# A change to a kernel

A Trainium2 kernel in Tile. Each change is traced through the code before it is run; then its result is given, and at the end why.

## The kernel

This version passes the check below.

~~~python
from contextlib import ExitStack
import concourse.bass as bass
import concourse.tile as tile
from concourse import mybir
from concourse.masks import make_identity
from concourse._compat import with_exitstack
F32 = mybir.dt.float32
U8 = mybir.dt.uint8
AF = mybir.ActivationFunctionType
ALU = mybir.AluOpType
AX = mybir.AxisListType
PSUM = bass.MemoryType.PSUM
P = 128
EPS = 1e-5
MASKED = 3.0e38
FLOOR = -1.0e38
TINY = 1.0e-30
@with_exitstack
def xattn_ffn_kernel(
    ctx: ExitStack,
    tc: tile.TileContext,
    x: bass.AP,
    ctxT: bass.AP,
    mask: bass.AP,
    pbias: bass.AP,
    lnw: bass.AP,
    wqT: bass.AP,
    wkT: bass.AP,
    wvT: bass.AP,
    woT: bass.AP,
    wgT: bass.AP,
    wuT: bass.AP,
    wdT: bass.AP,
    ag: bass.AP,
    au: bass.AP,
    ad: bass.AP,
    out: bass.AP,
):
    nc = tc.nc
    B, S, D = x.shape
    H = pbias.shape[0]
    INTER = wgT.shape[1]
    T = B * S
    DC = D // P
    GH = 4
    NG = H // GH
    GW = GH * P
    TH = T // 512
    NI = (INTER + P - 1) // P
    assert S == P and D == 512 and T == 1024
    HC = DC // 2
    HW = GW // 2
    ADD, SUB = ALU.add, ALU.subtract
    def pools(stack):
        def pool(name, bufs=1, **kw):
            return stack.enter_context(tc.tile_pool(name=name, bufs=bufs, **kw))
        return pool
    pool = pools(ctx)
    const = pool("const")
    dram = pool("dram", space=bass.MemoryType.DRAM)
    attn = ExitStack()
    pool = pools(attn)
    wpool = pool("wpool", 4)
    spool = pool("spool", 2)
    toks = pool("toks")
    acts = pool("acts", 19)
    work = pool("work", 2, side="right")
    small = pool("small", 4, side="right")
    ps = pool("psA", 2, space=PSUM)
    def load_w(name, src, eng=None):
        t = wpool.tile([P, DC, GW], F32, tag="w", name=name)
        (eng or nc.sync).dma_start(t, src.rearrange("(c p) n -> p c n", p=P))
        return t
    def load_kv(g):
        cols = bass.ts(g, GW)
        wk = load_w(f"wk{g}", wkT[:, cols], nc.scalar if g == 0 else None)
        return wk, load_w(f"wv{g}", wvT[:, cols])
    def load_q(g):
        return load_w(f"wq{g}", wqT[:, bass.ts(g, GW)])
    ctx_sb = toks.tile([P, DC + 3, T], F32, tag="ctx", name="ctx_sb")
    for cs in (slice(HC, DC), slice(0, HC)):
        for th in range(TH):
            nc.sync.dma_start(
                ctx_sb[:, cs, bass.ts(th, 512)],
                ctxT[cs.start * P : cs.stop * P, bass.ts(th, 512)].rearrange(
                    "(c p) t -> p c t", p=P
                ),
            )
    x_in = [acts.tile([P, 2, D], F32, tag="a", name=f"x_{i}") for i in range(B // 2)]
    parked = [dram.tile([P, D], F32, name=f"parked_{b}") for b in range(B)]
    for b in range(B):
        nc.gpsimd.dma_start(x_in[b // 2][:, b % 2, :], x[b])
    kv_w = {0: load_kv(0)}
    q_w = {0: load_q(0)}
    lnw_sb = const.tile([P, DC], F32, name="lnw_sb")
    nc.sync.dma_start(lnw_sb, lnw.rearrange("(c p) -> p c", p=P))
    mask_u8 = const.tile([P, B, S], U8, name="mask_u8")
    nc.sync.dma_start(mask_u8, mask.rearrange("b q k -> q b k"))
    ident = const.tile([P, P], F32, name="ident")
    make_identity(nc, ident)
    mneg = const.tile([P, B, S], F32, name="mneg")
    nc.vector.tensor_scalar(mneg, mask_u8, 1.0, MASKED, ALU.subtract, ALU.mult)
    ag_sb = const.tile([P, NI], F32, name="ag_sb")
    au_sb = const.tile([P, NI], F32, name="au_sb")
    ad_sb = const.tile([P, D], F32, name="ad_sb")
    def rstd_of(dst, src, scale):
        nc.vector.tensor_scalar(dst, src, scale, EPS, ALU.mult, ALU.add)
        nc.scalar.activation(dst, dst, AF.Sqrt)
        nc.vector.reciprocal(dst, dst)
    def moments(mv, b, st, src):
        nc.vector.bn_stats(st, src)
        nc.vector.bn_aggr(mv[:, b, :], st)
    def transposed(y, b, dst, scale, tp):
        for c in range(DC):
            nc.tensor.transpose(tp[:, c, :], y[:, bass.ts(c, P)], ident)
        cols = dst[:, :DC, bass.ts(b, S)]
        if scale is None:
            nc.vector.tensor_copy(cols, tp)
        else:
            nc.vector.tensor_tensor(
                cols, tp, scale.unsqueeze(2).to_broadcast([P, DC, P]), ALU.mult
            )
    hT = toks.tile([P, DC + 3, T], F32, tag="hT", name="hT")
    mv1 = const.tile([P, B, 2], F32, name="mv1")
    def norm1(b):
        st = small.tile([P, nc.vector.BN_STATS_DIM], F32, tag="st", name=f"st_{b}")
        xb = x_in[b // 2][:, b % 2, :]
        moments(mv1, b, st, xb)
        rs = small.tile([P, 1], F32, tag="rs", name=f"rs_{b}")
        rstd_of(rs, mv1[:, b, 1:2], 1.0)
        y = work.tile([P, D], F32, tag="s", name=f"y_{b}", bufs=4)
        nc.vector.tensor_scalar(
            y, xb, mv1[:, b, 0:1], rs, ALU.subtract, ALU.mult
        )
        nc.gpsimd.tensor_tensor(xb, xb, y, ALU.add)
        nc.gpsimd.dma_start(parked[b], xb)
        sq = work.tile([P, D], F32, tag="aT", name=f"sq_{b}")
        ss = small.tile([P, 1], F32, tag="ss", name=f"ss_{b}")
        nc.scalar.activation(sq, y, AF.Square, accum_out=ss)
        rr = small.tile([P, 1], F32, tag="rr", name=f"rr_{b}")
        rstd_of(rr, ss, 1.0 / D)
        hn = work.tile([P, D], F32, tag="pT", name=f"hn_{b}")
        nc.vector.tensor_scalar_mul(hn, y, rr)
        transposed(hn, b, hT, lnw_sb, ps.tile([P, DC, P], F32, tag="pt", name="tp"))
    def sums_a(eng, a11, a12, a21, a22, s1, s2, s4):
        eng.tensor_tensor(s1, a21, a22, ADD)
        eng.tensor_tensor(s2, s1, a11, SUB)
        eng.tensor_tensor(a21, a11, a21, SUB)
        eng.tensor_tensor(s4, a12, s2, SUB)
        return {1: a11, 2: a12, 3: s4, 4: a22, 5: s1, 6: s2, 7: a21}
    def sums_b(eng, b11, b12, b21, b22, t1, t2, t4):
        eng.tensor_tensor(t1, b12, b11, SUB)
        eng.tensor_tensor(t2, b22, t1, SUB)
        eng.tensor_tensor(b12, b22, b12, SUB)
        eng.tensor_tensor(t4, b21, t2, SUB)
        return {1: b11, 2: b21, 3: b22, 4: t4, 5: t1, 6: t2, 7: b12}
    def combine_rows(name, w):
        a11, a12 = w[:, :HC, :HW], w[:, HC:, :HW]
        a21, a22 = w[:, :HC, HW:], w[:, HC:, HW:]
        s = spool.tile([P, 3, HC, HW], F32, tag="S", name=f"S_{name}")
        s1, s2, s4 = s[:, 0], s[:, 1], s[:, 2]
        return sums_a(nc.gpsimd, a11, a12, a21, a22, s1, s2, s4)
    def combine_tokens(src):
        b11, b12 = src[:, :HC, :512], src[:, :HC, 512:]
        b21, b22 = src[:, HC:DC, :512], src[:, HC:DC, 512:]
        t1, t2, t4 = (
            src[:, DC + i, :].rearrange("p (c n) -> p c n", c=HC) for i in range(3)
        )
        return sums_b(nc.vector, b11, b12, b21, b22, t1, t2, t4)
    def seven(name, tiles, product, part):
        def bank(i):
            return [
                ps.tile([P, 512], F32, tag="mm", name=f"mm_{name}_{i}_{t}") for t in tiles
            ]
        m = bank(2)
        for t in tiles:
            product(2, t, m[t], True)
            nc.scalar.copy(part(1, 1, t), m[t])
            yield
        m = bank(1)
        for t in tiles:
            product(1, t, m[t], True)
            nc.vector.tensor_tensor(part(1, 1, t), part(1, 1, t), m[t], ADD)
            yield
        for i, r, c in ((6, 1, 2), (7, 2, 2), (4, 2, 1)):
            for t in tiles:
                product(i, t, m[t], False)
                nc.scalar.copy(part(r, c, t), m[t])
                yield
        m = bank(5)
        for i, r, c in ((5, 2, 2), (3, 1, 2)):
            for t in tiles:
                product(i, t, m[t], i == 5)
                nc.vector.tensor_tensor(part(r, c, t), part(r, c, t), m[t], ADD)
                yield
    def project_T(name, w, src, heads):
        for j in range(GH):
            heads.append(acts.tile([P, T], F32, tag="a", name=f"{name}_{j}"))
        def product(i, t, out, first):
            for c in range(HC):
                nc.tensor.matmul(
                    out, w[i][:, c, bass.ts(t, P)], src[i][:, c, :],
                    start=(first and c == 0), stop=(c == HC - 1), skip_group_check=True,
                )
        def part(r, c, t):
            return heads[2 * (r - 1) + t][:, bass.ts(c - 1, 512)]
        yield from seven(name, range(2), product, part)
    def project_V(name, w, src, pairs):
        for i in range(B // 2):
            pairs.append(acts.tile([P, 2, GW], F32, tag="a", name=f"{name}_{i}"))
        def product(i, t, out, first):
            for k in range(2):
                for c in range(HC):
                    nc.tensor.matmul(
                        out[:, bass.ts(k, HW)],
                        src[i][:, c, bass.ts(2 * t + k, S)], w[i][:, c, :],
                        start=(first and k == 0 and c == 0), stop=(c == HC - 1),
                        skip_group_check=True,
                    )
        def part(r, c, t):
            return pairs[2 * (c - 1) + t][:, :, bass.ts(r - 1, HW)]
        yield from seven(name, range(2), product, part)
    def probabilities(g, b, qT, kT, pb):
        cols = bass.ts(b, S)
        n = f"{g}_{b}"
        s = work.tile([P, GH, S], F32, tag="s", name=f"s_{n}", bufs=4)
        nc.gpsimd.tensor_tensor(
            s, pb, mneg[:, b : b + 1, :].to_broadcast([P, GH, S]), ALU.add
        )
        sc = ps.tile([P, GH, S], F32, tag="sc", name=f"sc_{n}")
        for j in range(GH):
            nc.tensor.matmul(
                sc[:, j, :], qT[:, j, bass.ts(b % 2, S)], kT[j][:, cols], start=True, stop=True
            )
        nc.vector.tensor_tensor(s, sc, s, ALU.add)
        mx = small.tile([P, GH], F32, tag="mx", name=f"mx_{n}")
        nc.vector.tensor_reduce(mx, s, AX.X, ALU.max)
        nmx = small.tile([P, GH], F32, tag="nmx", name=f"nmx_{n}")
        nc.vector.tensor_scalar(nmx, mx, FLOOR, -1.0, ALU.max, ALU.mult)
        sm = small.tile([P, GH], F32, tag="sm", name=f"sm_{n}")
        for j in range(GH):
            nc.scalar.activation(
                s[:, j, :], s[:, j, :], AF.Exp,
                bias=nmx[:, j : j + 1], accum_out=sm[:, j : j + 1],
            )
        ri = small.tile([P, GH], F32, tag="ri", name=f"ri_{n}")
        nc.vector.tensor_scalar_max(ri, sm, TINY)
        nc.vector.reciprocal(ri, ri)
        nc.vector.tensor_tensor(
            s, s, ri.unsqueeze(2).to_broadcast([P, GH, S]), ALU.mult
        )
        return s
    def transpose_p(g, b, p):
        n = f"{g}_{b}"
        pt = ps.tile([P, GH, S], F32, tag="pt", name=f"pt_{n}")
        for j in range(GH):
            nc.tensor.transpose(pt[:, j, :], p[:, j, :], ident)
        pT = work.tile([P, GH, S], F32, tag="pT", name=f"pT_{n}")
        nc.scalar.copy(pT, pt)
        return pT
    att = [
        [dram.tile([P, 2, GH, S], F32, name=f"att_{g}_{i}") for i in range(B // 2)]
        for g in range(NG)
    ]
    def attend(g, b, pT, v):
        n = f"{g}_{b}"
        av = ps.tile([P, GH, S], F32, tag="av", name=f"av_{n}")
        for j in range(GH):
            nc.tensor.matmul(
                av[:, j, :], v[b // 2][:, b % 2, bass.ts(j, P)], pT[:, j, :],
                start=True, stop=True,
            )
        aT = work.tile([P, GH, S], F32, tag="aT", name=f"aT_{n}")
        nc.vector.tensor_copy(aT, av)
        nc.sync.dma_start(att[g][b // 2][:, b % 2], aT)
    pend = []
    def advance(lag):
        while len(pend) > lag:
            g, b, p, v = pend.pop(0)
            attend(g, b, transpose_p(g, b, p), v)
    def kv(g, out):
        wk, wv = kv_w.pop(g)
        kT, v = [], []
        out[g] = kT, v
        yield from project_T(f"k{g}", combine_rows(f"k{g}", wk), ctx_t, kT)
        yield from project_V(f"v{g}", combine_rows(f"v{g}", wv), ctx_t, v)
    queries = [dram.tile([P, GH, T], F32, name=f"queries_{g}") for g in range(NG)]
    ctx_t = combine_tokens(ctx_sb)
    kvs = {}
    for n, _ in enumerate(kv(0, kvs)):
        if n % 2 == 1 and n < 2 * B:
            norm1(n // 2)
    h_t = combine_tokens(hT)
    nf = INTER // P
    for t, src in ((ag_sb, ag), (au_sb, au)):
        nc.sync.dma_start(t[:, :nf], src[: nf * P].rearrange("(c p) -> p c", p=P))
        if INTER % P:
            nc.sync.dma_start(t[: INTER % P, nf : nf + 1], src[nf * P :].unsqueeze(1))
    nc.sync.dma_start(ad_sb, ad.partition_broadcast(P))
    for g in range(NG):
        if g + 1 < NG:
            q_w[g + 1] = load_q(g + 1)
        else:
            kv_w[1] = load_kv(1)
        heads = []
        for _ in project_T(f"q{g}", combine_rows(f"q{g}", q_w.pop(g)), h_t, heads):
            pass
        for j in range(GH):
            nc.sync.dma_start(queries[g][:, j, :], heads[j])
    def load_bias(g):
        pb = work.tile([P, GH, S], F32, tag="pb", name=f"pb{g}")
        nc.sync.dma_start(pb, pbias[g * GH : (g + 1) * GH].rearrange("h q k -> q h k"))
        return pb
    def load_queries(g, i):
        q = acts.tile([P, GH, 2 * S], F32, tag="a", name=f"q_{g}_{i}")
        nc.sync.dma_start(q, queries[g][:, :, bass.ts(i, 2 * S)])
        return q
    todo = [(g, i) for g in range(NG) for i in range(B // 2)]
    biases, ahead = {0: load_bias(0)}, {}
    for n in todo[:2]:
        ahead[n] = load_queries(*n)
    for g in range(NG):
        kT, v = kvs.pop(g)
        pb = biases.pop(g)
        if g + 1 < NG:
            biases[g + 1] = load_bias(g + 1)
        if g + 2 < NG:
            kv_w[g + 2] = load_kv(g + 2)
        products = kv(g + 1, kvs) if g + 1 < NG else iter(())
        for b in range(B):
            if b % 2 == 0:
                qT = ahead.pop((g, b // 2))
                at = todo.index((g, b // 2)) + 2
                if at < len(todo):
                    ahead[todo[at]] = load_queries(*todo[at])
            pend.append((g, b, probabilities(g, b, qT, kT, pb), v))
            advance(2)
            for _ in range(4 if b % 2 else 3):
                next(products, None)
    advance(0)
    attn.close()
    outp, ffn = ExitStack(), ExitStack()
    pool = pools(outp)
    wos = pool("wos", NG, reuse_waits="tile")
    ats = pool("ats", 5, reuse_waits="tile")
    keep = pools(ffn)("keep", side="right", reuse_waits="tile")
    work = pool("work3", 2, side="right", reuse_waits="tile")
    ps = pool("psO", 7, space=PSUM, reuse_waits="tile")
    h2T = keep.tile([P, DC, T], F32, name="h2T")
    x1 = keep.tile([P, B, D], F32, name="x1")
    for b in range(B):
        nc.sync.dma_start(x1[:, b, :], parked[b])
    mv2 = const.tile([P, B, 2], F32, name="mv2")
    rs2 = const.tile([P, B], F32, name="rs2")
    wo_t = []
    for g in range(NG):
        w = wos.tile([P, GH, D], F32, tag="w", name=f"wo{g}")
        nc.sync.dma_start(w, woT[bass.ts(g, GW), :].rearrange("(c p) n -> p c n", p=P))
        t = wos.tile([P, 3, HC, HW], F32, tag="T", name=f"T_o{g}")
        wo_t.append(sums_b(
            nc.gpsimd, w[:, :HC, :HW], w[:, :HC, HW:], w[:, HC:, :HW], w[:, HC:, HW:],
            t[:, 0], t[:, 1], t[:, 2],
        ))
    def attended(g, i):
        a = ats.tile([P, 2, GH, S], F32, tag="a", name=f"a_{g}_{i}")
        nc.sync.dma_start(a, att[g][i])
        s = ats.tile([P, 3, HC, S], F32, tag="S", name=f"S_a{g}_{i}")
        return sums_a(
            nc.vector, a[:, 0, :HC], a[:, 0, HC:], a[:, 1, :HC], a[:, 1, HC:],
            s[:, 0], s[:, 1], s[:, 2],
        )
    for i in range(B // 2):
        banks = [ps.tile([P, 2, HW], F32, tag="m", name=f"m{k}_{i}") for k in range(4)]
        m = {n: banks[k // 2][:, k % 2, :] for k, n in enumerate((1, 2, 6, 7, 4, 5, 3))}
        for g in range(NG):
            sa = attended(g, i)
            for k, n in enumerate((1, 2, 6, 7, 4, 5, 3)):
                for c in range(HC):
                    nc.tensor.matmul(
                        m[n], sa[n][:, c, :], wo_t[g][n][:, c, :],
                        start=(g == 0 and c == 0 and k % 2 == 0),
                        stop=(g == NG - 1 and c == HC - 1), skip_group_check=True,
                    )
        r1, r2 = x1[:, 2 * i, :], x1[:, 2 * i + 1, :]
        u = work.tile([P, 3, HW], F32, tag="u", name=f"u_{i}")
        nc.scalar.copy(u[:, 0], m[1])
        nc.vector.tensor_tensor(u[:, 1], u[:, 0], m[6], ADD)
        nc.vector.tensor_tensor(u[:, 2], u[:, 1], m[7], ADD)
        nc.vector.tensor_tensor(r1[:, :HW], r1[:, :HW], m[2], ADD)
        nc.gpsimd.tensor_tensor(r1[:, :HW], r1[:, :HW], u[:, 0], ADD)
        nc.vector.tensor_tensor(r1[:, HW:], r1[:, HW:], m[5], ADD)
        nc.vector.tensor_tensor(r1[:, HW:], r1[:, HW:], m[3], ADD)
        nc.gpsimd.tensor_tensor(r1[:, HW:], r1[:, HW:], u[:, 1], ADD)
        nc.vector.tensor_tensor(r2, r2, banks[2][:].rearrange("p a n -> p (a n)"), ADD)
        nc.vector.tensor_tensor(
            r2.rearrange("p (a n) -> p a n", a=2), r2.rearrange("p (a n) -> p a n", a=2),
            u[:, 2:3].to_broadcast([P, 2, HW]), ADD,
        )
        for b in (2 * i, 2 * i + 1):
            st = work.tile([P, nc.vector.BN_STATS_DIM], F32, tag="st", name=f"st2_{b}")
            moments(mv2, b, st, x1[:, b, :])
        pair = slice(2 * i, 2 * i + 2)
        rstd_of(rs2[:, pair], mv2[:, pair, 1], 1.0)
        for b in (2 * i, 2 * i + 1):
            y = work.tile([P, D], F32, tag="y", name=f"y2_{b}")
            nc.vector.tensor_scalar(
                y, x1[:, b, :], mv2[:, b, 0:1], rs2[:, b : b + 1], ALU.subtract, ALU.mult
            )
            transposed(
                y, b, h2T, None, ps.tile([P, DC, P], F32, tag="tp", name="tp2", bufs=1)
            )
    outp.close()
    pool = pools(ffn)
    fw = pool("fw", reuse_waits="tile")
    acts = pool("act", NI, reuse_waits="tile")
    work = pool("work4", 2, side="right", reuse_waits="tile")
    ps = pool("psF", 2, space=PSUM, reuse_waits="tile")
    NB = (INTER + GW - 1) // GW
    def load_gate_up(i):
        c0, n = i * GW, min(GW, INTER - i * GW)
        tiles = []
        for nm, src in (("wg", wgT), ("wu", wuT)):
            t = fw.tile([P, DC, GW], F32, tag="w", name=f"{nm}_{i}", bufs=4)
            nc.sync.dma_start(
                t[:, :, :n], src[:, c0 : c0 + n].rearrange("(c p) n -> p c n", p=P)
            )
            tiles.append(t)
        return tiles
    def load_down():
        t = fw.tile([P, NI, D], F32, tag="wd", name="wd")
        full = INTER // P
        nc.sync.dma_start(t[:, :full, :], wdT[: full * P, :].rearrange("(c p) n -> p c n", p=P))
        if INTER % P:
            nc.sync.dma_start(t[: INTER % P, full, :], wdT[full * P :, :])
        return t
    gate_up = [load_gate_up(0)]
    wd = load_down()
    act = []
    for ic in range(NI):
        m = min(P, INTER - ic * P)
        if ic % GH == 0 and ic // GH + 1 < NB:
            gate_up.append(load_gate_up(ic // GH + 1))
        wg, wu = gate_up[ic // GH]
        wc = slice((ic % GH) * P, (ic % GH) * P + m)
        act.append(acts.tile([P, T], F32, tag="a", name=f"act_{ic}"))
        for th in range(TH):
            cols = bass.ts(th, 512)
            gp = ps.tile([P, 512], F32, tag="mm", name=f"gp_{th}_{ic}")
            for c in range(DC):
                nc.tensor.matmul(
                    gp[:m], wg[:, c, wc], h2T[:, c, cols], start=(c == 0), stop=(c == DC - 1)
                )
            up = ps.tile([P, 512], F32, tag="up", name=f"up_{th}_{ic}")
            for c in range(DC):
                nc.tensor.matmul(
                    up[:m], wu[:, c, wc], h2T[:, c, cols], start=(c == 0), stop=(c == DC - 1)
                )
            sg = work.tile([P, 512], F32, tag="pT", name=f"sg_{th}_{ic}")
            nc.scalar.activation(sg[:m], gp[:m], AF.Sigmoid, scale=ag_sb[:m, ic : ic + 1])
            nc.vector.scalar_tensor_tensor(
                sg[:m], gp[:m], ag_sb[:m, ic : ic + 1], sg[:m], ALU.mult, ALU.mult
            )
            nc.vector.scalar_tensor_tensor(
                act[ic][:m, cols], up[:m], au_sb[:m, ic : ic + 1], sg[:m], ALU.mult, ALU.mult
            )
    for b in range(B):
        o = ps.tile([P, D], F32, tag="o", name=f"dn_{b}")
        for ic in range(NI):
            m = min(P, INTER - ic * P)
            nc.tensor.matmul(
                o, act[ic][:m, bass.ts(b, S)], wd[:m, ic, :],
                start=(ic == 0), stop=(ic == NI - 1),
            )
        r = work.tile([P, D], F32, tag="aT", name=f"r_{b}")
        nc.vector.tensor_tensor(r, o, ad_sb, ALU.mult)
        nc.vector.tensor_tensor(r, r, x1[:, b, :], ALU.add)
        nc.sync.dma_start(out[b], r)
    ffn.close()
_OUT = ((8, 128, 512), 'float32')
def kernel(**inputs):
    import numpy as _np
    import concourse.bacc as _bacc
    import concourse.tile as _tile
    from concourse import mybir as _mybir
    from concourse.bass_utils import run_bass_kernel_spmd as _run
    a = {k: _np.asarray(v) for k, v in inputs.items()}
    c = a["ctx_4096"]
    laid = {
        "x": a["x"],
        "ctxT": c.reshape(-1, c.shape[-1]).T,
        "mask": a["mask_BxSxS2_bk0"],
        "pbias": a["L0_xattn_position_bias"],
        "lnw": a["L0_xattn_ln_weight"],
        "wqT": a["L0_xattn_w_q"].T,
        "wkT": a["L0_xattn_w_k"].T,
        "wvT": a["L0_xattn_w_v"].T,
        "woT": a["L0_xattn_w_out"].T,
        "wgT": a["L0_ffn_Wg"].T,
        "wuT": a["L0_ffn_Wu"].T,
        "wdT": a["L0_ffn_Wd"].T,
        "ag": a["L0_ffn_ag"],
        "au": a["L0_ffn_au"],
        "ad": a["L0_ffn_ad"],
    }
    nc = _bacc.Bacc("TRN2", target_bir_lowering=False, num_devices=1)
    arrays, args = {}, []
    for name, v in laid.items():
        v = _np.ascontiguousarray(v)
        arrays[f"in_{name}_dram"] = v
        args.append(nc.dram_tensor(f"in_{name}_dram", v.shape, _mybir.dt.from_np(v.dtype), kind="ExternalInput").ap())
    args.append(nc.dram_tensor("out_0_dram", _OUT[0], _mybir.dt.from_np(_np.dtype(_OUT[1])), kind="ExternalOutput").ap())
    with _tile.TileContext(nc) as tc:
        xattn_ffn_kernel(tc, *args)
    r = _run(nc, [arrays], core_ids=[0])
    return r.results[0]["out_0_dram"]
~~~

## The check

Each version is built for the chip and then run in the instruction-level simulator with its race detector on. The run must end, and the outputs must be finite and agree with the reference within bounds. A version can fail by a data race, a semaphore race, a deadlock, NaN or inf, wrong values, a read of memory that it has not written, or a refusal by the build. The simulator fills memory that was never written with NaN and refuses most reads of bytes that still belong to an earlier tile. Tile gives a tile its slot at its first write; tiles of one tag take their slots in the order in which the code first writes them, while other ready work may be reordered; a deadlock over slots is found when the kernel is built. The race detector takes semaphore waits and drains, with what follows from them, as order. Queue order serves between TensorE's matmuls and transposes, except in the row-tile case below; on another engine it does not order a compute instruction's write after an earlier compute instruction's read, whatever the distance. It also counts as data races, when nothing orders them, two engines on one PSUM bank and 32-partition quadrant, reads included; two matmuls from different row tiles of one tiling mode into one bank and quadrant; and two Pool instructions in which different Q7 cores both read or both write the same 16 partitions, the cores being counted from each operand's start partition. A wait on an engine's compute instruction covers its earlier compute instructions. Most reads of SBUF or PSUM bytes last written under another tensor's name are refused, padding included.

## Change 1, to the kernel above

~~~diff
--- before.py
+++ after.py
@@ -1,3 +1,4 @@
+import itertools
 from contextlib import ExitStack
 import concourse.bass as bass
 import concourse.tile as tile
@@ -58,39 +59,47 @@
     pool = pools(ctx)
     const = pool("const")
     dram = pool("dram", space=bass.MemoryType.DRAM)
-    attn = ExitStack()
-    pool = pools(attn)
-    wpool = pool("wpool", 4)
-    spool = pool("spool", 2)
-    toks = pool("toks")
-    acts = pool("acts", 19)
-    work = pool("work", 2, side="right")
-    small = pool("small", 4, side="right")
-    ps = pool("psA", 2, space=PSUM)
-    def load_w(name, src, eng=None):
+    acts = pool("acts", 19, reuse_waits="tile")
+    work = pool("work", 2, side="right", reuse_waits="tile")
+    small = pool("small", 4, side="right", reuse_waits="tile")
+    proj, rows, attn = ExitStack(), ExitStack(), ExitStack()
+    toks = pools(proj)("toks", reuse_waits="tile")
+    spool = pools(proj)("spool", 2, reuse_waits="tile")
+    wpool = pools(proj)("wpool", 4, reuse_waits="tile")
+    hpool = pools(rows)("hpool", side="right", reuse_waits="tile")
+    ps = pools(attn)("psA", 2, space=PSUM)
+    def load_w(name, src):
         t = wpool.tile([P, DC, GW], F32, tag="w", name=name)
-        (eng or nc.sync).dma_start(t, src.rearrange("(c p) n -> p c n", p=P))
+        nc.sync.dma_start(t, src.rearrange("(c p) n -> p c n", p=P))
         return t
     def load_kv(g):
         cols = bass.ts(g, GW)
-        wk = load_w(f"wk{g}", wkT[:, cols], nc.scalar if g == 0 else None)
-        return wk, load_w(f"wv{g}", wvT[:, cols])
+        return load_w(f"wk{g}", wkT[:, cols]), load_w(f"wv{g}", wvT[:, cols])
     def load_q(g):
         return load_w(f"wq{g}", wqT[:, bass.ts(g, GW)])
     ctx_sb = toks.tile([P, DC + 3, T], F32, tag="ctx", name="ctx_sb")
-    for cs in (slice(HC, DC), slice(0, HC)):
-        for th in range(TH):
-            nc.sync.dma_start(
-                ctx_sb[:, cs, bass.ts(th, 512)],
-                ctxT[cs.start * P : cs.stop * P, bass.ts(th, 512)].rearrange(
-                    "(c p) t -> p c t", p=P
-                ),
-            )
+    wk0 = wpool.tile([P, DC, GW], F32, tag="w", name="wk0")
+    wv0 = wpool.tile([P, DC, GW], F32, tag="w", name="wv0")
+    def load_part(eng, t, src, fh, cols):
+        eng.dma_start(
+            t[:, bass.ts(fh, HC), cols],
+            src[bass.ts(fh, D // 2), cols].rearrange("(c p) n -> p c n", p=P),
+        )
+    lo, hi, both = slice(0, HW), slice(HW, GW), slice(0, GW)
+    for fh in (1, 0):
+        load_part(nc.scalar, wk0, wkT, fh, lo)
+        load_part(nc.sync, ctx_sb, ctxT, fh, slice(0, 512))
+    for fh in (1, 0):
+        load_part(nc.scalar, wv0, wvT, fh, lo)
+        load_part(nc.sync, ctx_sb, ctxT, fh, slice(512, T))
+        load_part(nc.scalar, wk0, wkT, fh, hi)
+    for fh in (1, 0):
+        load_part(nc.scalar, wv0, wvT, fh, hi)
+    kv_w = {0: (wk0, wv0)}
     x_in = [acts.tile([P, 2, D], F32, tag="a", name=f"x_{i}") for i in range(B // 2)]
     parked = [dram.tile([P, D], F32, name=f"parked_{b}") for b in range(B)]
     for b in range(B):
-        nc.gpsimd.dma_start(x_in[b // 2][:, b % 2, :], x[b])
-    kv_w = {0: load_kv(0)}
+        nc.sync.dma_start(x_in[b // 2][:, b % 2, :], x[b])
     q_w = {0: load_q(0)}
     lnw_sb = const.tile([P, DC], F32, name="lnw_sb")
     nc.sync.dma_start(lnw_sb, lnw.rearrange("(c p) -> p c", p=P))
@@ -110,17 +119,16 @@
     def moments(mv, b, st, src):
         nc.vector.bn_stats(st, src)
         nc.vector.bn_aggr(mv[:, b, :], st)
-    def transposed(y, b, dst, scale, tp):
+    def transposed(y, cols, scale, tp):
         for c in range(DC):
             nc.tensor.transpose(tp[:, c, :], y[:, bass.ts(c, P)], ident)
-        cols = dst[:, :DC, bass.ts(b, S)]
         if scale is None:
             nc.vector.tensor_copy(cols, tp)
         else:
             nc.vector.tensor_tensor(
                 cols, tp, scale.unsqueeze(2).to_broadcast([P, DC, P]), ALU.mult
             )
-    hT = toks.tile([P, DC + 3, T], F32, tag="hT", name="hT")
+    hT = hpool.tile([P, DC + 3, T], F32, tag="hT", name="hT")
     mv1 = const.tile([P, B, 2], F32, name="mv1")
     def norm1(b):
         st = small.tile([P, nc.vector.BN_STATS_DIM], F32, tag="st", name=f"st_{b}")
@@ -140,18 +148,20 @@
         rr = small.tile([P, 1], F32, tag="rr", name=f"rr_{b}")
         rstd_of(rr, ss, 1.0 / D)
         hn = work.tile([P, D], F32, tag="pT", name=f"hn_{b}")
-        nc.vector.tensor_scalar_mul(hn, y, rr)
-        transposed(hn, b, hT, lnw_sb, ps.tile([P, DC, P], F32, tag="pt", name="tp"))
+        nc.scalar.activation(hn, y, AF.Copy, scale=rr)
+        transposed(
+            hn, hT[:, :DC, bass.ts(b, S)], lnw_sb, ps.tile([P, DC, P], F32, tag="pt", name="tp")
+        )
     def sums_a(eng, a11, a12, a21, a22, s1, s2, s4):
         eng.tensor_tensor(s1, a21, a22, ADD)
         eng.tensor_tensor(s2, s1, a11, SUB)
         eng.tensor_tensor(a21, a11, a21, SUB)
         eng.tensor_tensor(s4, a12, s2, SUB)
         return {1: a11, 2: a12, 3: s4, 4: a22, 5: s1, 6: s2, 7: a21}
-    def sums_b(eng, b11, b12, b21, b22, t1, t2, t4):
+    def sums_b(eng, b11, b12, b21, b22, t1, t2, t4, eng3=None):
         eng.tensor_tensor(t1, b12, b11, SUB)
         eng.tensor_tensor(t2, b22, t1, SUB)
-        eng.tensor_tensor(b12, b22, b12, SUB)
+        (eng3 or eng).tensor_tensor(b12, b22, b12, SUB)
         eng.tensor_tensor(t4, b21, t2, SUB)
         return {1: b11, 2: b21, 3: b22, 4: t4, 5: t1, 6: t2, 7: b12}
     def combine_rows(name, w):
@@ -166,7 +176,7 @@
         t1, t2, t4 = (
             src[:, DC + i, :].rearrange("p (c n) -> p c n", c=HC) for i in range(3)
         )
-        return sums_b(nc.vector, b11, b12, b21, b22, t1, t2, t4)
+        return sums_b(nc.vector, b11, b12, b21, b22, t1, t2, t4, nc.gpsimd)
     def seven(name, tiles, product, part):
         def bank(i):
             return [
@@ -282,14 +292,22 @@
         wk, wv = kv_w.pop(g)
         kT, v = [], []
         out[g] = kT, v
-        yield from project_T(f"k{g}", combine_rows(f"k{g}", wk), ctx_t, kT)
-        yield from project_V(f"v{g}", combine_rows(f"v{g}", wv), ctx_t, v)
+        keys = project_T(f"k{g}", combine_rows(f"k{g}", wk), ctx_t, kT)
+        if g:
+            yield from keys
+            yield from project_V(f"v{g}", combine_rows(f"v{g}", wv), ctx_t, v)
+        else:
+            yield from itertools.islice(keys, 4)
+            values = project_V(f"v{g}", combine_rows(f"v{g}", wv), ctx_t, v)
+            yield from itertools.islice(values, 4)
+            yield from keys
+            yield from values
     queries = [dram.tile([P, GH, T], F32, name=f"queries_{g}") for g in range(NG)]
     ctx_t = combine_tokens(ctx_sb)
     kvs = {}
     for n, _ in enumerate(kv(0, kvs)):
-        if n % 2 == 1 and n < 2 * B:
-            norm1(n // 2)
+        if n % 2 == 1 and 5 <= n < 5 + 2 * B:
+            norm1((n - 5) // 2)
     h_t = combine_tokens(hT)
     nf = INTER // P
     for t, src in ((ag_sb, ag), (au_sb, au)):
@@ -307,6 +325,29 @@
             pass
         for j in range(GH):
             nc.sync.dma_start(queries[g][:, j, :], heads[j])
+    rows.close()
+    outp = ExitStack()
+    wos = pools(outp)("wosA", 2, side="right", reuse_waits="tile")
+    wo_t = {}
+    def load_wo(g):
+        src = woT[bass.ts(g, GW), :].rearrange("(c p) n -> p c n", p=P)
+        if g == NG - 1:
+            up, dn, t12, t4 = (
+                acts.tile([P, 2, D], F32, tag="a", name=f"wo{g}_{k}") for k in range(4)
+            )
+            nc.sync.dma_start(up, src[:, :HC])
+            nc.sync.dma_start(dn, src[:, HC:])
+            t1, t2, t4 = (
+                t.rearrange("p (c n) -> p c n", c=HC) for t in (t12[:, 0], t12[:, 1], t4[:, 0])
+            )
+        else:
+            w = wos.tile([P, GH, D], F32, tag="w", name=f"wo{g}")
+            nc.sync.dma_start(w, src)
+            t = wos.tile([P, 3, HC, HW], F32, tag="T", name=f"T_o{g}")
+            up, dn, t1, t2, t4 = w[:, :HC], w[:, HC:], t[:, 0], t[:, 1], t[:, 2]
+        wo_t[g] = sums_b(
+            nc.gpsimd, up[:, :, :HW], up[:, :, HW:], dn[:, :, :HW], dn[:, :, HW:], t1, t2, t4
+        )
     def load_bias(g):
         pb = work.tile([P, GH, S], F32, tag="pb", name=f"pb{g}")
         nc.sync.dma_start(pb, pbias[g * GH : (g + 1) * GH].rearrange("h q k -> q h k"))
@@ -327,65 +368,56 @@
         if g + 2 < NG:
             kv_w[g + 2] = load_kv(g + 2)
         products = kv(g + 1, kvs) if g + 1 < NG else iter(())
+        if g in (1, 2):
+            load_wo(g - 1)
+        if g == NG - 1:
+            proj.close()
+            wos = pools(outp)("wosB", NG - 3, reuse_waits="tile")
         for b in range(B):
             if b % 2 == 0:
                 qT = ahead.pop((g, b // 2))
                 at = todo.index((g, b // 2)) + 2
                 if at < len(todo):
                     ahead[todo[at]] = load_queries(*todo[at])
+            if g == NG - 1 and b < NG - 2:
+                load_wo(b + 2)
             pend.append((g, b, probabilities(g, b, qT, kT, pb), v))
             advance(2)
             for _ in range(4 if b % 2 else 3):
                 next(products, None)
     advance(0)
     attn.close()
-    outp, ffn = ExitStack(), ExitStack()
-    pool = pools(outp)
-    wos = pool("wos", NG, reuse_waits="tile")
-    ats = pool("ats", 5, reuse_waits="tile")
-    keep = pools(ffn)("keep", side="right", reuse_waits="tile")
-    work = pool("work3", 2, side="right", reuse_waits="tile")
     ps = pool("psO", 7, space=PSUM, reuse_waits="tile")
-    h2T = keep.tile([P, DC, T], F32, name="h2T")
-    x1 = keep.tile([P, B, D], F32, name="x1")
-    for b in range(B):
-        nc.sync.dma_start(x1[:, b, :], parked[b])
     mv2 = const.tile([P, B, 2], F32, name="mv2")
     rs2 = const.tile([P, B], F32, name="rs2")
-    wo_t = []
-    for g in range(NG):
-        w = wos.tile([P, GH, D], F32, tag="w", name=f"wo{g}")
-        nc.sync.dma_start(w, woT[bass.ts(g, GW), :].rearrange("(c p) n -> p c n", p=P))
-        t = wos.tile([P, 3, HC, HW], F32, tag="T", name=f"T_o{g}")
-        wo_t.append(sums_b(
-            nc.gpsimd, w[:, :HC, :HW], w[:, :HC, HW:], w[:, HC:, :HW], w[:, HC:, HW:],
-            t[:, 0], t[:, 1], t[:, 2],
-        ))
     def attended(g, i):
-        a = ats.tile([P, 2, GH, S], F32, tag="a", name=f"a_{g}_{i}")
+        a = acts.tile([P, 2, GH, S], F32, tag="a", name=f"a_{g}_{i}")
         nc.sync.dma_start(a, att[g][i])
-        s = ats.tile([P, 3, HC, S], F32, tag="S", name=f"S_a{g}_{i}")
+        s = acts.tile([P, 3, HC, S], F32, tag="a", name=f"S_a{g}_{i}")
         return sums_a(
             nc.vector, a[:, 0, :HC], a[:, 0, HC:], a[:, 1, :HC], a[:, 1, HC:],
             s[:, 0], s[:, 1], s[:, 2],
         )
-    for i in range(B // 2):
+    def out_products(i, order):
         banks = [ps.tile([P, 2, HW], F32, tag="m", name=f"m{k}_{i}") for k in range(4)]
         m = {n: banks[k // 2][:, k % 2, :] for k, n in enumerate((1, 2, 6, 7, 4, 5, 3))}
-        for g in range(NG):
+        for g in order:
             sa = attended(g, i)
             for k, n in enumerate((1, 2, 6, 7, 4, 5, 3)):
                 for c in range(HC):
                     nc.tensor.matmul(
                         m[n], sa[n][:, c, :], wo_t[g][n][:, c, :],
-                        start=(g == 0 and c == 0 and k % 2 == 0),
-                        stop=(g == NG - 1 and c == HC - 1), skip_group_check=True,
+                        start=(g == order[0] and c == 0 and k % 2 == 0),
+                        stop=(g == order[-1] and c == HC - 1), skip_group_check=True,
                     )
-        r1, r2 = x1[:, 2 * i, :], x1[:, 2 * i + 1, :]
-        u = work.tile([P, 3, HW], F32, tag="u", name=f"u_{i}")
+        return m, banks
+    def residual(i, xs, m, banks):
+        r1, r2 = xs[:, 0, :], xs[:, 1, :]
+        u = work.tile([P, 2, HW], F32, tag="s", name=f"u_{i}", bufs=4)
+        w = work.tile([P, HW], F32, tag="s", name=f"u7_{i}", bufs=4)
         nc.scalar.copy(u[:, 0], m[1])
         nc.vector.tensor_tensor(u[:, 1], u[:, 0], m[6], ADD)
-        nc.vector.tensor_tensor(u[:, 2], u[:, 1], m[7], ADD)
+        nc.vector.tensor_tensor(w, u[:, 1], m[7], ADD)
         nc.vector.tensor_tensor(r1[:, :HW], r1[:, :HW], m[2], ADD)
         nc.gpsimd.tensor_tensor(r1[:, :HW], r1[:, :HW], u[:, 0], ADD)
         nc.vector.tensor_tensor(r1[:, HW:], r1[:, HW:], m[5], ADD)
@@ -394,27 +426,24 @@
         nc.vector.tensor_tensor(r2, r2, banks[2][:].rearrange("p a n -> p (a n)"), ADD)
         nc.vector.tensor_tensor(
             r2.rearrange("p (a n) -> p a n", a=2), r2.rearrange("p (a n) -> p a n", a=2),
-            u[:, 2:3].to_broadcast([P, 2, HW]), ADD,
-        )
-        for b in (2 * i, 2 * i + 1):
-            st = work.tile([P, nc.vector.BN_STATS_DIM], F32, tag="st", name=f"st2_{b}")
-            moments(mv2, b, st, x1[:, b, :])
+            w.unsqueeze(1).to_broadcast([P, 2, HW]), ADD,
+        )
+    def norm2(i, xs, h2):
+        for k in range(2):
+            st = small.tile([P, nc.vector.BN_STATS_DIM], F32, tag="st", name=f"st2_{i}_{k}")
+            moments(mv2, 2 * i + k, st, xs[:, k, :])
         pair = slice(2 * i, 2 * i + 2)
         rstd_of(rs2[:, pair], mv2[:, pair, 1], 1.0)
-        for b in (2 * i, 2 * i + 1):
-            y = work.tile([P, D], F32, tag="y", name=f"y2_{b}")
+        for k in range(2):
+            b = 2 * i + k
+            y = work.tile([P, D], F32, tag="aT", name=f"y2_{b}")
             nc.vector.tensor_scalar(
-                y, x1[:, b, :], mv2[:, b, 0:1], rs2[:, b : b + 1], ALU.subtract, ALU.mult
+                y, xs[:, k, :], mv2[:, b, 0:1], rs2[:, b : b + 1], ALU.subtract, ALU.mult
             )
             transposed(
-                y, b, h2T, None, ps.tile([P, DC, P], F32, tag="tp", name="tp2", bufs=1)
-            )
-    outp.close()
-    pool = pools(ffn)
-    fw = pool("fw", reuse_waits="tile")
-    acts = pool("act", NI, reuse_waits="tile")
-    work = pool("work4", 2, side="right", reuse_waits="tile")
-    ps = pool("psF", 2, space=PSUM, reuse_waits="tile")
+                y, h2[:, :, bass.ts(k, S)], None,
+                ps.tile([P, DC, P], F32, tag="tp", name="tp2", bufs=1),
+            )
     NB = (INTER + GW - 1) // GW
     def load_gate_up(i):
         c0, n = i * GW, min(GW, INTER - i * GW)
@@ -433,38 +462,54 @@
         if INTER % P:
             nc.sync.dma_start(t[: INTER % P, full, :], wdT[full * P :, :])
         return t
-    gate_up = [load_gate_up(0)]
-    wd = load_down()
-    act = []
-    for ic in range(NI):
+    x1, h2T = [], []
+    for i in range(B // 2):
+        last = i + 1 == B // 2
+        m, banks = out_products(i, [2, 3, 4, 5, 6, 7, 0, 1] if last else list(range(NG)))
+        x1.append(acts.tile([P, 2, D], F32, tag="a", name=f"x1_{i}"))
+        for k in range(2):
+            nc.sync.dma_start(x1[i][:, k, :], parked[2 * i + k])
+        h2T.append(acts.tile([P, DC, 2 * S], F32, tag="a", name=f"h2T_{i}"))
+        if last:
+            outp.close()
+            fw = pool("fw", reuse_waits="tile")
+            gate_up = [load_gate_up(0), load_gate_up(1)]
+            wd = load_down()
+        residual(i, x1[i], m, banks)
+        norm2(i, x1[i], h2T[i])
+    act = [None] * NI
+    for ic, th in sorted(
+        ((ic, th) for ic in range(NI) for th in range(TH)), key=lambda n: (n[0] + 2 * n[1], n[1])
+    ):
         m = min(P, INTER - ic * P)
-        if ic % GH == 0 and ic // GH + 1 < NB:
-            gate_up.append(load_gate_up(ic // GH + 1))
+        if th == 0 and ic % GH == 2 and ic // GH + 2 < NB:
+            gate_up.append(load_gate_up(ic // GH + 2))
         wg, wu = gate_up[ic // GH]
         wc = slice((ic % GH) * P, (ic % GH) * P + m)
-        act.append(acts.tile([P, T], F32, tag="a", name=f"act_{ic}"))
-        for th in range(TH):
-            cols = bass.ts(th, 512)
-            gp = ps.tile([P, 512], F32, tag="mm", name=f"gp_{th}_{ic}")
-            for c in range(DC):
-                nc.tensor.matmul(
-                    gp[:m], wg[:, c, wc], h2T[:, c, cols], start=(c == 0), stop=(c == DC - 1)
-                )
-            up = ps.tile([P, 512], F32, tag="up", name=f"up_{th}_{ic}")
-            for c in range(DC):
-                nc.tensor.matmul(
-                    up[:m], wu[:, c, wc], h2T[:, c, cols], start=(c == 0), stop=(c == DC - 1)
-                )
-            sg = work.tile([P, 512], F32, tag="pT", name=f"sg_{th}_{ic}")
-            nc.scalar.activation(sg[:m], gp[:m], AF.Sigmoid, scale=ag_sb[:m, ic : ic + 1])
-            nc.vector.scalar_tensor_tensor(
-                sg[:m], gp[:m], ag_sb[:m, ic : ic + 1], sg[:m], ALU.mult, ALU.mult
-            )
-            nc.vector.scalar_tensor_tensor(
-                act[ic][:m, cols], up[:m], au_sb[:m, ic : ic + 1], sg[:m], ALU.mult, ALU.mult
-            )
+        if th == 0:
+            act[ic] = acts.tile([P, T], F32, tag="a", name=f"act_{ic}")
+        up_gate = []
+        for w, nm in ((wg, "gp"), (wu, "up")):
+            o = ps.tile([P, 512], F32, tag="m", name=f"{nm}_{th}_{ic}")
+            for k in range(2):
+                for c in range(DC):
+                    nc.tensor.matmul(
+                        o[:m, bass.ts(k, 2 * S)], w[:, c, wc], h2T[2 * th + k][:, c, :],
+                        start=(c == 0 and k == 0), stop=(c == DC - 1), skip_group_check=True,
+                    )
+            up_gate.append(o)
+        gp, up = up_gate
+        sg = work.tile([P, 512], F32, tag="pT", name=f"sg_{th}_{ic}")
+        nc.scalar.activation(sg[:m], gp[:m], AF.Sigmoid, scale=ag_sb[:m, ic : ic + 1])
+        nc.vector.scalar_tensor_tensor(
+            sg[:m], gp[:m], ag_sb[:m, ic : ic + 1], sg[:m], ALU.mult, ALU.mult
+        )
+        nc.vector.scalar_tensor_tensor(
+            act[ic][:m, bass.ts(th, 512)], up[:m], au_sb[:m, ic : ic + 1], sg[:m],
+            ALU.mult, ALU.mult,
+        )
     for b in range(B):
-        o = ps.tile([P, D], F32, tag="o", name=f"dn_{b}")
+        o = ps.tile([P, D], F32, tag="m", name=f"dn_{b}")
         for ic in range(NI):
             m = min(P, INTER - ic * P)
             nc.tensor.matmul(
@@ -473,9 +518,8 @@
             )
         r = work.tile([P, D], F32, tag="aT", name=f"r_{b}")
         nc.vector.tensor_tensor(r, o, ad_sb, ALU.mult)
-        nc.vector.tensor_tensor(r, r, x1[:, b, :], ALU.add)
+        nc.vector.tensor_tensor(r, r, x1[b // 2][:, b % 2, :], ALU.add)
         nc.sync.dma_start(out[b], r)
-    ffn.close()
 _OUT = ((8, 128, 512), 'float32')
 def kernel(**inputs):
     import numpy as _np
~~~

### Trace

1. The diff, in order.
 - Pools: `acts`, `work`, `small` move to `ctx`. `toks`, `spool`, `wpool` go under `proj`, `hpool` under `rows`, `psA` under `attn`.
 - Loads: `ctx_sb`, `wk0`, `wv0` arrive in parts on the sync and scalar queues, and `x_in` moves to sync.
 - `transposed` takes its destination columns; `hT` moves to `hpool`; `hn` is made by a ScalarE Copy.
 - The third sum of `combine_tokens` goes to Pool.
 - `kv(0)` interleaves keys and values by `islice` (tags `mm`, `a`, `S`); `norm1` starts at yield 5.
 - `load_wo` uses `wosA`, `wosB` and four `acts` tiles.
 - `proj` closes at the last group.
 - Output products, `residual`, `norm2`: `x1`, `h2T`, `a_`, `S_a` become `acts` tiles.
 - FFN: skewed (ic, th) order, PSUM tag `m`.

2. Does SBUF still hold the first phase? With NG = 8 (the list `[2, 3, 4, 5, 6, 7, 0, 1]`), B = 8, and NI about 11 (INTER is not printed; 19 slots minus 4 `x1` and 4 `h2T` leaves 11):
 - const: 32 + 1024 + 512 + 4096 + 128 + 2048 + 64 + 64 + 32 = 8000.
 - acts: 19 × 4096 = 77824.
 - work: `s` 8192 + `aT` 4096 + `pT` 4096 + `pb` 4096 = 20480.
 - small: 8 tags × 4 × 32 = 1024.
 - toks 28672, spool 12288, wpool 32768, hpool 28672.
 - The sum is 209728 bytes. The Trainium skill's SBUF page gives about 208 KiB usable, so it fits by about 3,100.
 - Later, `wosA` is 2 × (8 + 6) = 28 KiB, exactly hpool's former 28 KiB. `wosB` is 5 × 14 = 70 KiB in the 72 KiB that `proj` leaves. `fw` is 4 × 8 + 22 = 54 KiB after `outp.close()`.

3. Are the split loads complete before use? `load_part` writes chunks `bass.ts(fh, HC)` for fh 1 and 0, in column halves `lo` and `hi` for both weights, and tokens 0–511 and 512–1023 for `ctx_sb`. Every byte that the sums read is written. The three extra chunks of `ctx_sb` are written first by `t1`, `t2`, `t4`. Tile orders the reads after the DMAs.

4. The third sum on Pool: `(eng3 or eng).tensor_tensor(b12, b22, b12, SUB)` overwrites `b12`, which `t1` read on VectorE. All operands are SBUF, legal for Pool, and Tile tracks the write-after-read across engines. `nc.scalar.activation(hn, y, AF.Copy, scale=rr)` takes a [P, 1] scale, which ScalarE accepts. Neither gives a fault.

5. Interleaved `kv(0)`. One `seven` yields 2 (product 2) + 2 (product 1) + 6 (products 6, 7, 4) + 4 (5, 3) = 14. `islice(keys, 4)` stops at the yield after product 1, t = 1, and consumes no fifth item. What does `keys` hold at that point? `m = bank(1)` gave it two `mm` tiles, and the next lines are `product(i, t, m[t], False)` for 6, 7, 4: these accumulate onto those same two tiles. So both stay live across the pause.

6. How many `mm` slots exist? `pools(attn)("psA", 2, space=PSUM)` gives two per tag, and tags `mm`, `pt`, `sc`, `av` fill all eight banks. Keys' bank(1) therefore owns both `mm` slots. Next in the code comes `values`: its `bank(2)` needs two new `mm` tiles, first written by product 2. They must wait for the release of keys' bank(1), which depends on every accessor of it, including products 6, 7, 4 and their copies, traced later.

7. Could reordering close this? Products 6, 7, 4 of the keys need no new `mm` slot, and other ready work may be moved ahead of the blocked values matmul. TensorE is therefore not necessarily stuck. The destinations of the copies have to be checked as well.
 - Keys: `heads[2 * (r - 1) + t]`. Products 2, 1 and 6 have r = 1 and write heads 0 and 1, which already have slots. Product 7 has (r, c) = (2, 2): its `nc.scalar.copy(part(r, c, t), m[t])` is the first write of heads 2 and 3, tag `a`.
 - Values: `pairs[2 * (c - 1) + t]`. Product 2 has (1, 1): its copy is the first write of pairs 0 and 1, also tag `a` of `acts`.
 - In code order the first writes of tag `a` are: x_0..x_3, heads 0, 1, pairs 0, 1, then heads 2, 3.

8. Tiles of one tag are first written in the order in which the code writes them. So the copy into heads 2 stands after the copy into pairs 0. The chain is:
 - copy into pairs 0 needs values product 2;
 - values product 2 needs an `mm` slot, held by keys' bank(1);
 - releasing that tile needs keys' product 7 copy, into heads 2 (t = 0) or heads 3 (t = 1);
 - that copy needs heads 2 and 3 to get their slots, after pairs 0 and 1.
 The chain returns to its start. Free `acts` slots (6 of 19 used at that point) do not help, because order and not count holds heads 2 back.

9. Would strict code order do better? No: values product 2 then waits directly for keys' products 6, 7 and 4, which stand behind it. Before the change `yield from project_T` ran to its end before `project_V` asked for a bank, so each `mm` tile's last use came before the next tile's first write.

10. `norm1` at n = 5, 7, …, 19 makes eight calls, all within 28 yields, using `pt` and not `mm`. For g ≥ 1 the sequence is unchanged, and 4 × 4 + 3 × 4 = 28 calls of `next` finish it before `proj.close()`.

11. Remaining places, briefly. In `out_products` `start` is set only for the first of `order`, c = 0, even k; the second half of each bank finds its bits cleared and overwrites. In the FFN `start=(c == 0 and k == 0)` does the same for two 256-column halves. The skew key `ic + 2*th` lets th 0 finish an ic before th 1, so `act[ic]` exists, and `gate_up[2]` is appended at ic = 2. `psO` has 7 + 1 banks. None of these shows a fault.

12. Weighing: the slot cycle in `kv(0)` holds in code order and under the permitted reordering alike, and the build meets it before any simulation. The one escape would be a scheduler that lets heads 2 overtake pairs 0 within tag `a`, against the stated rule. The forecast is a deadlock found at the build.

Verdict before the run: it deadlocks (chance of passing: 6 in 100).

### Result

The version deadlocked.

~~~text
DeadlockException: Deadlock detected!
Tile S_q0_542 (needed by I-543, InstTensorTensor from kernel.py::156) is waiting for a slot of tag 'S' of pool 'spool' (bufs=2); all of that tag's slots are held by S_k0_181, S_v0_206.
Tile mm_v0_2_0_215 (needed by I-217, InstMatmult from kernel.py::224) is waiting for a slot of tag 'mm' of pool 'psA' (bufs=2); all of that tag's slots are held by mm_k0_1_0_198, mm_k0_1_1_199.
Tile wq2_603 (needed by I-604, InstDMACopy from kernel.py::73) is waiting for a slot of tag 'w' of pool 'wpool' (bufs=4); all of that tag's slots are held by wk0_85, wq0_119, wq1_540, wv0_86.
Tile pb2_1470 (needed by I-1471, InstDMACopy from kernel.py::353) is waiting for a slot of tag 'pb' of pool 'work' (bufs=2); all of that tag's slots are held by pb0_1050, pb1_1056.
Tile s_0_4_1239 (needed by I-1240, InstTensorTensor from kernel.py::237) is waiting for a slot of tag 's' of pool 'work' (bufs=4); all of that tag's slots are held by s_0_0_1064, s_0_1_1107, s_0_2_1142, s_0_3_1187.
If the tiles on a line above must be live at the same time, raise bufs= for their tag or give some of them another tag.
  line 556, in kernel: with _tile.TileContext(nc) as tc:
~~~

## Trying a fix

Steps 5 to 8 found it: mm_v0_2_0_215 waits for a slot while mm_k0_1_0_198 and mm_k0_1_1_199 hold both. The paused keys keep their two accumulators, so the first group's values need two banks of another tag; `sc` is idle until the scores.

~~~diff
--- before.py
+++ after.py
@@ -181,5 +181,6 @@
         def bank(i):
             return [
-                ps.tile([P, 512], F32, tag="mm", name=f"mm_{name}_{i}_{t}") for t in tiles
+                ps.tile([P, 512], F32, tag="sc" if name == "v0" else "mm", name=f"mm_{name}_{i}_{t}")
+                for t in tiles
             ]
         m = bank(2)
~~~

The `v0` products now write `sc` banks, so pairs 0 and 1 get their data and heads 2 and 3 follow in order. Both tags keep two slots of 2 KiB, and PSUM stays at eight banks. The remaining risk is a fault that the deadlock hid in the later parts: the reuse of released pool space, the 19 `acts` slots or the new output phase. The counts found there fit, so a pass is likely. Chance of passing: 80 in 100.

The patched version passed the check.

The run confirms that v0's banks under `sc` end the deadlock and that nothing it hid fails this check; the patched version was not run on a chip. The patch cures the fault: the interleaving stays, and `mm` and `sc` keep two slots each. The first scores now wait for the release of v0's last banks; in the code all query products stand between the two. No other place needs mending.

## Why change 1 failed

Deciding rule, of Tile: a tile takes its slot at its first write, and tiles of one tag are first written in code order. The message prints the `mm` link; the link through tag `a`, heads 2 behind pairs 0, is inferred from the code, because no `a` line is printed. The first kernel ran `project_T` to its end before `project_V` asked for a bank.

On a chip. The build stops while the instructions are being ordered, so no program exists and nothing reaches a chip.

The trace in hindsight. Steps 5 to 8 decided it: both `mm` slots held across the pause, and heads 2 ordered behind pairs 0. Step 9's last clause is too wide, by the code: inside bank(1) the tile of t = 1 is first written before the last use of the tile of t = 0; what holds is that a bank's last uses come before the next bank's first writes. Recounted: 2 + 2 + 6 + 4 = 14 yields, 209728 bytes, about 3,100 spare, 28 `next` calls. Step 7's allowance for reordering is borne out: s_0_0 to s_0_3 hold all four `s` slots, so the y tiles of `norm1`, traced later than I-217, had already been released. NI = 11 in step 2 was a guess from the slot count, since INTER is not printed. The patched version's pass settles that the pool layout of step 2, the `norm1` calls and product counts of step 10, and the output and FFN phases of step 11 get through this check.

To carry over. When two generators that were run one after the other are interleaved, list the tiles each still holds at the pause and compare them with the bufs of every tag the other will first write. Check also that first-write order within a shared tag does not put the holder's release behind the waiter.
